# A change to a kernel

A Trainium2 kernel in raw Bass. Each change is traced through the code before it is run; then its result is given, and at the end why.

## The inputs

From the reference program:

~~~python
kernel_name = 'mk_gnn_preln_d2_gnn_r8_f61d4e'
~~~

The reference program's inputs, by name, type and shape:

~~~text
x: float32 [12500, 64]
src: int32 [212500]
dst: int32 [212500]
edge_attr_64: float32 [212500, 64]
L0_gnn_W1: float32 [128, 64]
L0_gnn_b1: float32 [64]
L0_gnn_W2: float32 [64, 64]
L0_gnn_b2: float32 [64]
L1_gnn_u: float32 [1, 16]
L1_gnn_W1a: float32 [128, 128]
L1_gnn_b1a: float32 [128]
L1_gnn_g1a: float32 [128]
L1_gnn_be1a: float32 [128]
L1_gnn_W2a: float32 [128, 128]
L1_gnn_b2a: float32 [128]
L1_gnn_W1b: float32 [192, 128]
L1_gnn_b1b: float32 [128]
L1_gnn_g1b: float32 [128]
L1_gnn_be1b: float32 [128]
L1_gnn_W2b: float32 [128, 64]
L1_gnn_b2b: float32 [64]
~~~

## The kernel

This version passes the check below. Parts that the changes do not touch are left out, as marked.

~~~python
from contextlib import ExitStack
import concourse.bass as bass
from concourse import mybir
P = 128
ALU = mybir.AluOpType
ACT = mybir.ActivationFunctionType
AX = mybir.AxisListType
F32 = mybir.dt.float32
BF16 = mybir.dt.bfloat16
I32 = mybir.dt.int32
I16 = mybir.dt.int16
BIG = 1.0e38
EPS = 1e-5
def at_least(eng, semaphore, value):
    if isinstance(value, int) and value <= 0:
        return
    eng.wait_ge(semaphore, value)
def at_least_apart(eng, semaphore, value, passed):
    at_least(eng, semaphore, value)
    if not isinstance(value, int):
        eng.sem_inc(passed, 1)
class Chain:
    def __init__(self, eng, semaphore, per_step=0):
        self.eng, self.semaphore, self.per_step = eng, semaphore, per_step
# ... lines 25 to 35 left out
    def end(self):
        assert self.n == self.per_step
def pipeline(eng, steps, unroll, stages):
    for step in range(steps + max(lag for lag, _ in stages)):
        for lag, stage in stages:
            if 0 <= step - lag < steps:
                stage((step - lag) // unroll, (step - lag) % unroll)
def gnn_kernel(nc, x, src, dst, edge_attr, W1, b1, W2, b2, W1a, b1a, g1a, be1a, W2a, b2a,
               W1b, b1b, g1b, be1b, W2b, b2b, out):
    N, C = x.shape
    E = src.shape[0]
    HID = W1a.shape[1]
    assert C == 64 and HID == 128
    J = 4
    BLK = P * J
    STEP = 2 * BLK
    CHUNK_BITS = (4 * BLK).bit_length() - 1
    assert 4 * BLK == 1 << CHUNK_BITS
    CO = 2048
    NCO = -(-E // CO)
    EP = NCO * CO
    NBLK = EP // BLK
    HB = NBLK // 2
    MID = HB * BLK
    GRP = 256
    NGRP = EP // GRP
# ... lines 62 to 67 left out
    NI_PAD = NBLK // NODE_EVERY
    assert NI <= NI_PAD
    assert FULL_NI < NI <= 128 and REST > 0 and NBLK % 8 == 0 and HB % 4 == 0
    FULL_CO = E // CO
    LAST_BLK = E // BLK
    TAIL = E - LAST_BLK * BLK
    assert LAST_BLK == NBLK - 1 and TAIL % J == 0 and TAIL > 0
    NB = 10
    NSTEP = NI // NB
    NS = 5
# ... lines 78 to 80 left out
    assert 3 * P < NBLK <= 4 * P and N < PAD_DST and NGRP <= 1024
# ... lines 82 to 91 left out
    CHUNK = 4 * BLK
    assert CHUNK == CO
    hid_edges = dram("hid_edges", (NCO, P, CHUNK))
    sum_edges = hid_edges.rearrange("k p c -> (k p c)").rearrange("(e c) -> e c", c=HID)
    stack = ExitStack()
    with stack:
        def tensor(scope, name, shape, dt=F32):
            return scope.enter_context(nc.sbuf_tensor(name, shape, dt))
        def banks(scope, name, shape, dt=F32):
            return scope.enter_context(nc.psum_tensor(name, shape, dt))
        def sem(name):
            phase_sems.append(nc.alloc_semaphore(name))
            return phase_sems[-1]
# ... lines 105 to 110 left out
        ident = tensor(stack, "ident", [P, P])
# ... lines 112 to 117 left out
        sel2 = tensor(stack, "sel2", [2, P], BF16)
# ... lines 119 to 124 left out
        src_cols = node_sums[:, src_at:src_at + NBLK * J].bitcast(I32).rearrange("p (k j) -> p k j", j=J)
        spare_at = src_at + NBLK * J
        assert NI * P >= 2 * NI * C and NI * HID >= spare_at + 4 * BLK + CO + NI
        def norm_step(chain, k, stats, small, var_made, dev_made, made, result):
            dve = chain.eng
            chain.start(k)
            for i in range(NB):
                chain.inc(nc.vector.bn_stats(stats[:, i, :], nodes[:, bass.ds(k * NB + i, 1), :].rearrange("p a c -> p (a c)")))
# ... lines 133 to 144 left out
            for i in range(NB):
                nc.vector.tensor_scalar(result(i), nodes[:, bass.ds(k * NB + i, 1), :].rearrange("p a c -> p (a c)"),
# ... lines 147 to 156 left out
        with ExitStack() as s1:
# ... lines 158 to 169 left out
            src_rows = tensor(s1, "src_rows", [P, 4, BLK], I32)
            src_rows_f = node_sums[:, spare_at:spare_at + 4 * BLK].rearrange("p (g c) -> p g c", c=BLK)
            floor_tile = node_sums[:, spare_at + 4 * BLK:spare_at + 4 * BLK + CO]
            smaller = tensor(s1, "smaller", [P, NS, GRP], BF16)
            signs = tensor(s1, "signs", [P, NS, NGRP], BF16)
            node_m = node_sums[:, spare_at + 4 * BLK + CO:spare_at + 4 * BLK + CO + NI]
# ... lines 176 to 204 left out
            ps_src = ps_first[:, 1, :].rearrange("p (j q) -> p j q", j=J)
# ... lines 206 to 227 left out
            assert P * CO // C == 1 << PIECE_BITS and NI % 2 == 0
# ... lines 229 to 232 left out
            def _(sp):
# ... lines 234 to 238 left out
                sp.dma_start(edge_dst[FULL_CO:NCO, 0:E - FULL_CO * CO],
                             dst[FULL_CO * CO:E].rearrange("(p c) -> p c", p=1)).then_inc(dst_in, 16)
# ... lines 241 to 251 left out
                def fill(r, s):
                    at_least(sp, floor_out[s], 16 * r)
                    if not (isinstance(r, int) and r == 0):
                        sp.sem_inc(filled, 1)
                    sp.dma_start(floor_v[:, bass.ds(r * 2 + s, 1), :].rearrange("p n c -> p (n c)"), floor_tile[:, :]).then_inc(floor_out[s], 16)
                pipeline(sp, FILLS, 2, [(0, fill)])
# ... lines 258 to 269 left out
            def _(pool):
# ... lines 271 to 273 left out
                nc.gpsimd.memset(ident[:, :], 0.0).then_inc(consts, 1)
                nc.gpsimd.memset(sel2[:, :], 1.0).then_inc(consts, 1)
                pool.wait_ge(consts, 2)
                nc.gpsimd.affine_select(out=ident[:, :], in_=ident[:, :], compare_op=ALU.not_equal, fill=1.0, base=0,
                                        pattern=[[-1, P]], channel_multiplier=1).then_inc(consts, 1)
                nc.gpsimd.affine_select(out=sel2[:, :], in_=sel2[:, :], compare_op=ALU.is_ge, fill=0.0, base=0,
                                        pattern=[[1, P]], channel_multiplier=-C).then_inc(consts, 1)
                pool.wait_ge(consts, 4)
                nc.gpsimd.affine_select(out=sel2[:, :], in_=sel2[:, :], compare_op=ALU.is_ge, fill=0.0, base=C - 1,
# ... lines 283 to 291 left out
                for k in range(SSTEP):
                    pool.wait_ge(group_found, k + 1)
                    at_least(pool, start_made, k - SLOTS + 1)
                    for i in range(NS):
                        col = k * NS + i
                        pool.indirect_dma_start(out=entries[:, k % SLOTS, i, :], out_offset=None, in_=dst_groups,
                                                in_offset=bass.IndirectOffsetOnAxis(ap=group_idx[:, col:col + 1], axis=0)
# ... lines 299 to 302 left out
                for h in range(NI // 2):
# ... lines 304 to 306 left out
                    for i in (h, h + NI // 2):
                        pool.indirect_dma_start(out=recv_edges, out_offset=bass.IndirectOffsetOnAxis(ap=start_idx[:, i:i + 1], axis=0),
# ... lines 309 to 312 left out
                pool.indirect_dma_start(out=mid_row[:, :], out_offset=None, in_=recv_table,
                                        in_offset=bass.IndirectOffsetOnAxis(ap=mids[:, 1:2], axis=0)).then_inc(mid_gathered, 16)
            @block.tensor
            def _(pe):
                pe.wait_ge(consts, 3)
                pe.wait_ge(firsts_made, 1)
                for g in range(CO // GRP):
                    h, at = g // HALF_CO, g % HALF_CO * NCO
                    mm = nc.tensor.transpose(ps_first[0:1, h, at:at + NCO], firsts[:, g:g + 1], ident[0:NCO, 0:NCO])
                mm.then_inc(firsts_turned, 1)
                pe.wait_ge(row_made, 2)
                for h in range(2):
                    mm = nc.tensor.matmul(ps_first[:, h, 0:NGRP // 2], ones_row[:, :], first_row[:, h * (NGRP // 2):(h + 1) * (NGRP // 2)],
                                          start=True, stop=True)
                mm.then_inc(firsts_spread, 1)
                pe.wait_ge(w_made, 1)
                def turn(r, s):
# ... lines 330 to 332 left out
                    for q in range(NB // 2):
                        mm = nc.tensor.transpose(ps_t[:, q, :], normed[:, s, 2 * q:2 * q + 2, :].rearrange("p a c -> p (a c)"), ident[:, :])
                    mm.then_inc(normed_turned, 1)
                def product(r, s):
# ... lines 337 to 340 left out
                    for i in range(NB):
                        h = (i % 2) * C
                        mm = nc.tensor.matmul(ps_ab[:, i % 2, i // 2, :], normed_t[h:h + C, s, i // 2, :], w_ab[h:h + C, :], start=True, stop=True)
                    mm.then_inc(ab_made, 1)
                pipeline(pe, NSTEP, 2, [(0, turn), (0, product)])
# ... lines 346 to 350 left out
                for g in range(4):
                    rows = min(P, NBLK - g * P)
                    pe.wait_ge(src_f_made, g + 1)
                    at_least(pe, src_made, g)
                    for j in range(J):
                        mm = nc.tensor.transpose(ps_src[:, j, 0:rows], src_rows_f[0:rows, g, j::J], ident[0:rows, 0:rows])
                    mm.then_inc(src_turned, 1)
            @block.scalar
            def _(act):
# ... lines 360 to 365 left out
                for g in range(4):
                    rows = min(P, LAST_BLK - g * P)
                    act.dma_start(src_rows[0:rows, g, :],
                                  src[g * P * BLK:(g * P + rows) * BLK].rearrange("(p c) -> p c", c=BLK)).then_inc(src_in, 16)
                act.dma_start(src_rows[LAST_BLK - 3 * P:NBLK - 3 * P, 3, 0:TAIL],
                              src[LAST_BLK * BLK:E].rearrange("(p c) -> p c", p=1)).then_inc(src_in, 16)
                act.wait_ge(firsts_ready, 2)
                def sum_signs(r, s):
                    k = r * SLOTS + s
                    at_least(act, signs_summed, NS * k)
                    for i in range(NS):
                        col = bass.ds(k * NS + i, 1)
# ... lines 378 to 391 left out
                def copy_send(r, s):
# ... lines 393 to 396 left out
                    nc.scalar.copy(send_sb[:, bass.ds(k * NB, NB), :].rearrange("p (q h) c -> p q h c", h=2),
                                   ps_ab[:, :, 0:NB // 2, C:2 * C].rearrange("p h q c -> p q h c")).then_inc(send_made, 1)
                pipeline(act, SSTEP, SLOTS, [(0, sum_signs), (2, deviation), (3, copy_turned), (4, copy_send)])
# ... lines 400 to 407 left out
            def _(dve):
                once = Chain(dve, sem("dve_once"))
                nc.vector.memset(prev_last[:, :], -1).then_inc(dst_padded, 1)
                nc.vector.memset(edge_dst[96:NCO, E - FULL_CO * CO:CO], PAD_DST).then_inc(dst_padded, 1)
                nc.vector.memset(floor_tile[:, :], -BIG).then_inc(floor_made, 1)
                nc.vector.memset(ones_row[:, :], 1.0).then_inc(row_made, 1)
                nc.vector.memset(start_f[:, NI:NI + 1], float(E)).then_inc(last_padded, 1)
# ... lines 415 to 431 left out
                def find_group(r, s):
                    k = r * SLOTS + s
                    part = bass.ds(k * NS, NS)
                    at_least(dve, signs_summed, NS * (k + 1))
                    group_chain.start(k)
                    group_chain.link(nc.vector.tensor_scalar(clamped[:, :], sign_sum[:, part], 2.0 - NGRP, 0.5, ALU.max, ALU.mult))
                    nc.vector.tensor_scalar(group_idx[:, part], clamped[:, :], NGRP / 2 - 1.0, None, ALU.add).then_inc(group_found, 1)
                    group_chain.link(nc.vector.tensor_scalar(group_f[:, part], clamped[:, :], NGRP / 2 - 1.0, None, ALU.add))
                    group_chain.end()
                def find_start(r, s):
# ... lines 442 to 445 left out
                    for i in range(NS):
                        entry_chain.inc(nc.vector.tensor_scalar(smaller[:, i, :], entries[:, s, i, :], node_f[:, bass.ds(k * NS + i, 1)], 0.0,
# ... lines 448 to 450 left out
                    nc.vector.scalar_tensor_tensor(out=start_f[:, bass.ds(k * NS, NS)], in0=group_f[:, bass.ds(k * NS, NS)],
                                                   scalar=float(GRP), in1=count[:, :], op0=ALU.mult, op1=ALU.add).then_inc(start_made, 1)
                def norm(r, s):
# ... lines 454 to 456 left out
                    if isinstance(k, int) and k == 0:
# ... lines 458 to 460 left out
                def add_bias(r, s):
# ... lines 462 to 465 left out
                    nc.vector.tensor_tensor(recv_sb[:, bass.ds(k * NB, NB), :].rearrange("p (q h) c -> p q h c", h=2),
# ... lines 467 to 470 left out
                pipeline(dve, SSTEP, SLOTS, [(0, find_group), (3, find_start), (1, norm), (4, add_bias)])
# ... lines 472 to 510 left out
                once.link(nc.vector.tensor_copy(mids_f[:, :], mids[:, :]))
                once.link(nc.vector.tensor_scalar(spans[:, :], node_f[:, :], mids_f[:, 0:1], None, ALU.is_equal))
                once.link(nc.vector.scalar_tensor_tensor(out=spans[:, :], in0=node_f[:, :], scalar=mids_f[:, 1:2],
                                                         in1=spans[:, :], op0=ALU.is_equal, op1=ALU.mult))
                nc.vector.tensor_scalar(spans_mid[:, :], spans[:, :], BIG, -BIG, ALU.mult, ALU.add)
                dve.wait_ge(src_in, 16 * 5)
                for g in range(4):
                    nc.vector.tensor_copy(src_rows_f[:, g, :], src_rows[:, g, :]).then_inc(src_f_made, 1)
                for g in range(4):
                    rows = min(P, NBLK - g * P)
                    dve.wait_ge(src_turned, g + 1)
                    nc.vector.tensor_copy(src_cols[:, g * P:g * P + rows, :],
                                          ps_src[:, :, 0:rows].rearrange("p j b -> p b j")).then_inc(src_made, 1)
# ... lines 524 to 547 stand in the diff
                                     "hidden_done", "msg_done", "max_done", "back_turned", "rows_made", "w2_clear", "w2_in"))
            fill_start = sem("fill_start")
            pool_passed, dve_passed = sem("pool_passed2"), sem("dve_passed2")
            block = s2.enter_context(nc.Block())
            @block.sync
            def _(sp):
                recv_v = recv_edges.rearrange("(k p j t) c -> p k (j t c)", p=P, j=J, t=2)
                max_v = max_edges.rearrange("(k p j t) c -> p k (j t c)", p=P, j=J, t=2)
                mask_v = same_max.rearrange("(t k c) -> t k c", t=2, k=HB)
                sp.wait_ge(w2_clear, 1)
                for h in range(2):
# ... lines 559 to 575 stand in the diff
                def gather(r, s):
                    k = r * U + s
                    at_least_apart(pool, send_turned, k - U + 1, pool_passed)
                    for t in range(2):
                        for j in range(J):
                            pool.indirect_dma_start(out=send_in[:, s, j, t, :], out_offset=None, in_=send_table,
                                                    in_offset=bass.IndirectOffsetOnAxis(ap=src_cols[:, t * HB + k, j:j + 1], axis=0)
                                                    ).then_inc(gathered[s], 16)
                pipeline(pool, HB, U, [(0, gather)])
            @block.tensor
            def _(pe):
                def message(r, s):
                    k = r * U + s
                    at_least(pe, hidden_done, k + 1)
                    at_least(pe, max_done, k)
                    nc.tensor.matmul(ps_msg[:, :], w2_twice[:, :], hidden[:, s % 2, :], start=True, stop=True).then_inc(msg_done, 1)
                def turn_back(r, s):
                    k = r * U + s
                    at_least(pe, max_done, k + 1)
                    at_least(pe, rows_made, k - 1)
                    for j in range(J):
                        mm = nc.tensor.transpose(ps_back[s % 2][:, j, :], maxima[:, s % 2, j::J], ident[:, :])
# ... lines 598 to 610 stand in the diff
                        mm = nc.tensor.transpose(ps_send[s % 2][:, j::J], send_in[:, s, j, :, :].rearrange("p t c -> p (t c)"), ident[:, :])
                    mm.then_inc(send_turned, 1)
                pe.wait_ge(w2_in, 32)
                pipeline(pe, HB, U, [(1, message), (2, turn_back), (0, turn_in)])
            @block.scalar
            def _(act):
                def copy_mask(r, s):
                    k = r * U + s
                    at_least(act, mask_spread, k + 1)
                    at_least(act, max_done, k - 1)
                    nc.scalar.copy(mask[:, s % 2, :], ps_mask[:, :]).then_inc(mask_copied, 1)
# ... lines 622 to 629 stand in the diff
                    at_least(act, msg_done, k - 1)
                    nc.scalar.activation(hidden[:, s % 2, :], joined[:, s % 2, :], ACT.Relu).then_inc(hidden_done, 1)
                pipeline(act, HB, U, [(2, copy_mask), (4, rows_out), (2, relu)])
            @block.vector
            def _(dve):
                nc.vector.memset(filled[:, 1, BLK - 1:BLK], -BIG).then_inc(fill_start, 1)
                nc.vector.memset(maxima[:, 1, BLK - 1:BLK], -BIG).then_inc(fill_start, 1)
                dve.wait_ge(fill_start, 2)
                def maximum(r, s):
                    k = r * U + s
                    at_least(dve, msg_done, k + 1)
                    at_least(dve, back_turned, k - 1)
                    at_least(dve, max_done, k)
                    nc.vector.tensor_tensor_scan(maxima[:, s % 2, :], mask[:, s % 2, :], ps_msg[:, :],
                                                 maxima[:, 1 - s % 2, BLK - 1:BLK], ALU.min, ALU.max).then_inc(max_done, 1)
                def fill(r, s):
                    k = r * U + s
                    at_least(dve, recv_turned, k + 1)
                    at_least(dve, mask_copied, k + 1)
                    at_least(dve, fill_done, k)
                    nc.vector.tensor_tensor_scan(filled[:, s % 2, :], mask[:, s % 2, :], ps_recv[s % 2][:, :],
                                                 filled[:, 1 - s % 2, BLK - 1:BLK], ALU.min, ALU.max).then_inc(fill_done, 1)
# ... lines 652 to 657 left out
                pipeline(dve, HB, U, [(1, maximum), (0, fill), (0, join)])
        end_phase()
        with ExitStack() as s3:
# ... lines 661 to 676 left out
            def _(sp):
# ... lines 678 to 680 left out
                def store(r, s):
                    k = r * 2 + s
                    at_least(sp, relu_made, k + 1)
                    sp.dma_start(table_v[:, bass.ds(k * NB, NB), :], table_rows[:, s, :, :]).then_inc(table_out[s], 16)
                pipeline(sp, NSTEP, 2, [(0, store)])
# ... lines 686 to 688 left out
            def _(pool):
                def gather(r, s):
                    k = r * 2 + s
                    at_least(pool, max_got[s], 16 * NB * r)
                    nc.gpsimd.tensor_copy(node_idx[:, s, :], end_row[:, bass.ds(k * NB, NB)]).then_inc(idx_copied, 1)
                    at_least(pool, idx_copied, k + 1)
                    at_least_apart(pool, max_used, k - 1, pool_passed)
                    for i in range(NB):
                        pool.indirect_dma_start(out=max_in[:, s, i, :], out_offset=None, in_=max_edges,
                                                in_offset=bass.IndirectOffsetOnAxis(ap=node_idx[:, s, i:i + 1], axis=0)).then_inc(max_got[s], 16)
                pipeline(pool, NSTEP, 2, [(0, gather)])
            @block.scalar
            def _(act):
                def step(r, s):
# ... lines 703 to 708 left out
                    nc.scalar.activation(norm_deg[:, bass.ds(k * NB, NB), 0:C], normed[:, s, :, :], ACT.Relu).then_inc(kept, 1)
                pipeline(act, NSTEP, 2, [(0, step)])
            @block.vector
            def _(dve):
# ... lines 713 to 715 left out
                def step(r, s):
                    k = r * 2 + s
                    cols = bass.ds(k * NB, NB)
# ... lines 719 to 726 left out
                    join_chain.link(nc.vector.tensor_tensor(with_mid[:, :, :], with_mid[:, :, :],
                                                            has_edge[:, cols].unsqueeze(2).broadcast_to([P, NB, C]), ALU.mult))
                    join_chain.link(nc.vector.tensor_tensor(nodes[:, cols, :], nodes[:, cols, :], with_mid[:, :, :], ALU.add))
                    join_chain.end()
                    at_least_apart(dve, kept, k - 1, dve_passed)
                    norm_step(norm_chain, k, stats, small, var_made, dev_made, normed_made, lambda i: normed[:, s, i, :])
                pipeline(dve, NSTEP, 2, [(0, step)])
        end_phase()
        keep = stack.enter_context(ExitStack())
        gain = tensor(keep, "gain", [P, 2])
        shift = tensor(keep, "shift", [P, 2])
        w_sum = tensor(keep, "w_sum", [P, HID])
# ... lines 739 to 748 stand in the diff
            sums = tensor(s4, "sums4", [P, 6])
            ps_pairs = [banks(s4, f"ps_pairs{b}", [P, BLK]) for b in range(2)]
            ps_hid = [banks(s4, f"ps_hid{b}", [P, BLK]) for b in range(2)]
            w2a = tensor(s4, "w2a", [P, HID])
            w2a_t = tensor(s4, "w2a_t", [P, HID])
            w1b_low = tensor(s4, "w1b_low", [P, HID])
            w1b_top = tensor(s4, "w1b_top", [C + 1, HID])
            b2a_col = tensor(s4, "b2a_col", [P, C + 1])
            w_norm = tensor(s4, "w_norm", [C + 1, HID])
            b1b_col = tensor(s4, "b1b_col", [P, 1])
            node_in = tensor(s4, "node_in", [P, 2, C + 1])
            node_t = tensor(s4, "node_t", [C + 1, 2, P])
            ps_node_t = banks(s4, "ps_node_t", [P, P])
            ps_node_h = banks(s4, "ps_node_h", [P, P])
# ... lines 763 to 771 stand in the diff
            pool_passed, dve_passed = sem("pool_passed4"), sem("dve_passed4")
            block = s4.enter_context(nc.Block())
            @block.sync
            def _(sp):
                attr_v = edge_attr[0:LAST_BLK * BLK, :].rearrange("(k p j) c -> p k (j c)", p=P, j=J)
                hid_v = hid_edges.rearrange("k p c -> p k c")
                sp.dma_start(w1a[:, :], W1a).then_inc(w_in, 16)
                with nc.allow_non_contiguous_dma(reason="one element per partition"):
                    for n, v in enumerate((b1a, g1a, be1a)):
                        sp.dma_start(vec[:, n:n + 1], v.rearrange("(p a) -> p a", a=1)).then_inc(w_in, 16)
                sp.dma_start(w2a[:, :], W2a).then_inc(prep_in, 16)
                sp.dma_start(w1b_low[:, :], W1b[C:C + HID, :]).then_inc(prep_in, 16)
                sp.wait_ge(cleared, 2)
                sp.dma_start(w1b_top[0:C, :], W1b[0:C, :]).then_inc(prep_in, 16)
                with nc.allow_non_contiguous_dma(reason="one element per partition"):
                    sp.dma_start(b2a_col[:, C:C + 1], b2a.rearrange("(p a) -> p a", a=1)).then_inc(prep_in, 16)
# ... lines 788 to 807 stand in the diff
                    k = r * U + s
                    at_least_apart(pool, turned, k - U + 1, pool_passed)
                    for j in range(J):
                        pool.indirect_dma_start(out=pairs[:, s, j, 0:C], out_offset=None, in_=norm_table,
                                                in_offset=bass.IndirectOffsetOnAxis(ap=src_cols[:, k, j:j + 1], axis=0)
                                                ).then_inc(gathered[s], 16)
                pipeline(pool, NBLK, U, [(0, gather)])
            @block.tensor
            def _(pe):
                def turn(r, s):
                    k = r * U + s
                    at_least(pe, edge_copied, k + 1)
                    at_least(pe, gathered[s], 16 * J * (r + 1))
                    at_least(pe, copied, k - 1)
                    for j in range(J):
                        mm = nc.tensor.transpose(ps_pairs[s % 2][:, j::J], pairs[:, s, j, :], ident[:, :])
                    mm.then_inc(turned, 1)
                def product(r, s):
                    k = r * U + s
                    at_least(pe, copied, k + 1)
                    at_least(pe, hid_made, k - 1)
                    nc.tensor.matmul(ps_hid[s % 2][:, :], w1a[:, :], pairs_t[:, s % 2, :], start=True, stop=True).then_inc(multiplied, 1)
                def turn_node(r, s):
# ... lines 831 to 835 left out
                    nc.tensor.transpose(ps_node_t[0:C + 1, :], node_in[:, q, :], ident[:, :]).then_inc(node_turned, 1)
                def product_node(r, s):
# ... lines 838 to 841 left out
                    if not (isinstance(i, int) and i > NI):
# ... lines 843 to 845 left out
                nc.tensor.transpose(ps_node_t[:, :], w2a[:, :], ident[:, :]).then_inc(w_turned, 1)
                pe.wait_ge(w_copied, 1)
                nc.tensor.matmul(ps_node_h[:, :], w2a_t[:, :], w1b_low[:, :], start=True, stop=True).then_inc(w_multiplied, 1)
                nc.tensor.matmul(ps_node_t[0:C + 1, :], b2a_col[:, :], w1b_low[:, :], start=True, stop=True).then_inc(w_multiplied, 1)
                pe.wait_ge(w_ready, 2)
                pe.wait_ge(w_in, 64)
                pipeline(pe, NBLK, U, [(0, turn), (1, product), (0, turn_node), (NODE_EVERY, product_node)])
            @block.scalar
            def _(act):
                def copy(r, s):
                    k = r * U + s
                    at_least(act, turned, k + 1)
                    at_least(act, multiplied, k - 1)
# ... lines 859 to 867 stand in the diff
                    i, q = r * (U // NODE_EVERY) + s // NODE_EVERY, s // NODE_EVERY
                    at_least(act, node_turned, i - 1)
                    nc.scalar.copy(node_in[:, q, :], norm_deg[:, bass.ds(i, 1), :].rearrange("p a c -> p (a c)")).then_inc(node_taken, 1)
                def copy_node(r, s):
                    if s % NODE_EVERY:
                        return
                    i, q = r * (U // NODE_EVERY) + s // NODE_EVERY, s // NODE_EVERY
                    at_least(act, node_turned, i + 1)
                    at_least(act, node_multiplied, i - 1)
                    nc.scalar.copy(node_t[:, q, :], ps_node_t[0:C + 1, :]).then_inc(node_copied, 1)
                def bias_node(r, s):
                    if s % NODE_EVERY:
# ... lines 880 to 882 left out
                    if isinstance(i, int) and i >= NI:
                        return
                    nc.scalar.activation(hid2[:, bass.ds(i * P, P)], ps_node_h[:, :], ACT.Identity, bias=b1b_col[:, 0:1]).then_inc(node_made, 1)
                def prepare():
                    act.wait_ge(w_turned, 1)
                    nc.scalar.copy(w2a_t[:, :], ps_node_t[:, :]).then_inc(w_copied, 1)
                    act.wait_ge(w_multiplied, 2)
                    nc.scalar.copy(w_sum[:, :], ps_node_h[:, :]).then_inc(w_ready, 1)
                def take_node_first(r, s):
                    if r == 0 and s == H:
                        prepare()
                    take_node(r, s)
                pipeline(act, NBLK, U, [(0, take_node_first), (H - 1, copy_edge), (H, copy), (H, copy_node), (U, bias_node)])
                act.wait_ge(root_ready, 1)
                nc.scalar.activation(sums[:, 3:4], sums[:, 2:3], ACT.Sqrt).then_inc(root_made, 1)
            @block.vector
            def _(dve):
# ... lines 900 to 907 stand in the diff
                    nc.vector.bn_stats(stats[:, bass.ds(k, 1), :].rearrange("p a q -> p (a q)"), part[:, 0:valid]).then_inc(stats_made, 1)
                nc.vector.memset(w1b_top[:, :], 0.0).then_inc(cleared, 1)
                nc.vector.memset(b2a_col[:, :], 0.0).then_inc(cleared, 1)
                dve.wait_ge(w_multiplied, 2)
                nc.vector.tensor_tensor(w_norm[:, :], ps_node_t[0:C + 1, :], w1b_top[:, :], ALU.add).then_inc(w_ready, 1)
                dve.wait_ge(w_in, 64)
                pipeline(dve, NBLK, U, [(0, finish)])
                dve.wait_ge(stats_made, NBLK)
                affine_of_norm(Chain(dve, sem("affine4")), root_ready, root_made, stats[:, :, :].rearrange("p k q -> p (k q)"),
                               sums, gain[:, 0:1], shift[:, 0:1], vec[:, 1:2], vec[:, 2:3])
        end_phase()
        with ExitStack() as s5:
            U = 12
            R = 3
            HR = 4
            JS = CHUNK // P
            HALF = CHUNK // 2
            CHUNKS = EP // CHUNK
            hid = tensor(s5, "hid5", [P, HR, CHUNK])
            masks = tensor(s5, "masks5", [NCO, CO], BF16)
            row_of = tensor(s5, "row_of", [P, P], BF16)
            total = tensor(s5, "total", [P, 2, CHUNK])
            rows = tensor(s5, "rows5", [P, R, JS * HID])
            ps_mask = [banks(s5, f"ps_mask5_{b}", [P, HALF]) for b in range(2)]
            ps_back = [banks(s5, f"ps_back5_{b}", [P, HALF]) for b in range(2)]
            loaded = [sem(f"loaded5_{i}") for i in range(HR)]
            stored = [sem(f"stored5_{i}") for i in range(R)]
            begun, masks_in, mask_spread, relu_done, sum_done, back_turned, rows_made = (
                sem(n + "5") for n in ("begun", "masks_in", "mask_spread", "relu_done", "sum_done", "back_turned", "rows_made"))
# ... lines 937 to 939 left out
            def _(sp):
                hid_v = hid_edges.rearrange("k p c -> p k c")
                sum_v = sum_edges.rearrange("(k p j) c -> p k (j c)", p=P, j=JS)
                def load(r, s):
                    k = r * U + s
                    at_least(sp, sum_done, 2 * (k - HR + 1))
                    sp.dma_start(hid[:, s % HR, :], hid_v[:, bass.ds(k, 1), :].rearrange("p a f -> p (a f)")).then_inc(loaded[s % HR], 16)
                    if isinstance(k, int) and k == 0:
                        sp.dma_start(masks[:, :], same_sum.rearrange("(p c) -> p c", c=CO)).then_inc(masks_in, 16)
                def confirm(r, s):
                    sp.wait_ge(stored[s % R], 16 * (r * (U // R) + s // R + 1))
                    sp.sem_inc(chunks_out, 1)
                def store(r, s):
                    k = r * U + s
                    at_least(sp, rows_made, 2 * (k + 1))
                    sp.dma_start(sum_v[:, bass.ds(k, 1), :].rearrange("p a f -> p (a f)"), rows[:, s % R, :]).then_inc(stored[s % R], 16)
                pipeline(sp, CHUNKS, U, [(5, store), (0, load), (8, confirm)])
            @block.gpsimd
            def _(pool):
                for i in range(NI):
# ... lines 960 to 962 left out
                    pool.indirect_dma_start(out=sum_in[:, i, :], out_offset=None, in_=sum_edges,
                                            in_offset=bass.IndirectOffsetOnAxis(ap=end_idx[:, i:i + 1], axis=0)).then_inc(sums_got, 16)
                pool.wait_ge(sums_got, 16 * NI)
            @block.tensor
            def _(pe):
                def spread(r, s, h):
# ... lines 969 to 973 left out
                    one_row = row_of[0:NCO, bass.ds(k, 1)].broadcast_to([NCO, P])
                    for a in range(0, HALF, BLK):
                        mm = nc.tensor.matmul(ps_mask[h][:, a:a + BLK], one_row, masks[:, h * HALF + a:h * HALF + a + BLK], start=True, stop=True)
                    mm.then_inc(mask_spread, 1)
                def turn_back(r, s, h):
# ... lines 979 to 981 left out
                    at_least(pe, rows_made, 2 * k + h - 1)
                    for j in range(JS // 2):
                        mm = nc.tensor.transpose(ps_back[h][:, j * P:(j + 1) * P], total[:, s % 2, h * (JS // 2) + j::JS], ident[:, :])
                    mm.then_inc(back_turned, 1)
                pe.wait_ge(begun, 2)
                pe.wait_ge(masks_in, 16)
                pipeline(pe, CHUNKS, U, [(0, lambda r, s: spread(r, s, 0)), (1, lambda r, s: turn_back(r, s, 0)),
                                         (0, lambda r, s: spread(r, s, 1)), (1, lambda r, s: turn_back(r, s, 1))])
            @block.scalar
            def _(act):
                def relu(r, s, h):
                    if h == 0:
                        at_least(act, loaded[s % HR], 16 * (r * (U // HR) + s // HR + 1))
                    part = hid[:, s % HR, h * HALF:(h + 1) * HALF]
                    nc.scalar.activation(part, part, ACT.Relu, bias=shift[:, 0:1], scale=gain[:, 0:1]).then_inc(relu_done, 1)
                def rows_out(r, s, h):
                    k = r * U + s
                    at_least(act, back_turned, 2 * k + h + 1)
                    if h == 0:
                        at_least(act, stored[s % R], 16 * (r * (U // R) + s // R))
                    nc.scalar.copy(rows[:, s % R, h * HALF:(h + 1) * HALF], ps_back[h][:, :]).then_inc(rows_made, 1)
                pipeline(act, CHUNKS, U, [(0, lambda r, s: relu(r, s, 0)), (2, lambda r, s: rows_out(r, s, 0)),
                                          (0, lambda r, s: relu(r, s, 1)), (2, lambda r, s: rows_out(r, s, 1))])
            @block.vector
            def _(dve):
                nc.vector.memset(total[:, 1, CHUNK - 1:CHUNK], 0.0).then_inc(begun, 1)
                nc.vector.tensor_copy(row_of[:, :], ident[:, :]).then_inc(begun, 1)
                dve.wait_ge(begun, 2)
                def running_sum(r, s, h):
                    k = r * U + s
                    at_least(dve, mask_spread, 2 * k + h + 1)
# ... lines 1013 to 1016 left out
                    before = total[:, 1 - s % 2, CHUNK - 1:CHUNK] if h == 0 else total[:, s % 2, HALF - 1:HALF]
                    part = slice(h * HALF, (h + 1) * HALF)
                    nc.vector.tensor_tensor_scan(total[:, s % 2, part], ps_mask[h][:, :], hid[:, s % HR, part],
                                                 before, ALU.mult, ALU.add).then_inc(sum_done, 1)
                pipeline(dve, CHUNKS, U, [(0, lambda r, s: running_sum(r, s, 0)), (0, lambda r, s: running_sum(r, s, 1))])
        end_phase()
        with ExitStack() as s6:
            NC = 5
            STEPS = NI // NC
            assert N // (NC * P) == STEPS - 1 and N - (STEPS - 1) * NC * P > NC * P // 2
# ... lines 1027 to 1041 left out
            (w_in, sum_scaled, sums_turned, sum_copied, multiplied, hid_made, stats_made, root_ready, root_made, affine_ready,
             relu_done, out_multiplied, partial_made, result_made) = (
                sem(n + "6") for n in ("w_in", "sum_scaled", "sums_turned", "sum_copied", "multiplied", "hid_made", "stats_made",
# ... lines 1045 to 1049 left out
            def _(sp):
# ... lines 1051 to 1055 left out
                full = N // (NC * P)
                rest = (N - full * NC * P) // P
                out_v = out[0:full * NC * P, :].rearrange("(i p) c -> p i c", p=P)
                def store(r, s):
                    k = r * Q + s
                    at_least(sp, result_made, k + 1)
                    if isinstance(k, int) and k == full:
                        sp.dma_start(out[full * NC * P:FULL_NI * P, :].rearrange("(i p) c -> p i c", p=P), result[:, s, 0:rest, :]).then_inc(out_done[s], 16)
                        sp.dma_start(out[FULL_NI * P:N, :], result[0:REST, s, rest, :]).then_inc(out_done[s], 16)
                    else:
                        sp.dma_start(out_v[:, bass.ds(k * NC, NC), :], result[:, s, :, :]).then_inc(out_done[s], 16)
                pipeline(sp, STEPS, Q, [(0, store)])
                for s in range(Q):
                    sp.wait_ge(out_done[s], 16 * (STEPS // Q + (s == full % Q)))
            @block.gpsimd
            def _(pool):
                def scale(r, s):
                    k = r * 2 + s
                    at_least_apart(pool, sums_turned, k - 1, pool_passed)
                    nc.gpsimd.tensor_tensor(sum_kept[:, s, :, :], sum_in[:, bass.ds(k * NC, NC), :],
                                            has_edge[:, bass.ds(k * NC, NC)].unsqueeze(2).broadcast_to([P, NC, HID]), ALU.mult).then_inc(sum_scaled, 1)
                pipeline(pool, STEPS, 2, [(0, scale)])
            @block.tensor
            def _(pe):
                def turn(r, s):
# ... lines 1081 to 1083 left out
                    for i in range(NC):
                        mm = nc.tensor.transpose(ps_turned[s][:, i * P:(i + 1) * P], sum_kept[:, s, i, :], ident[:, :])
                    mm.then_inc(sums_turned, 1)
                def product(r, s):
                    k = r * 2 + s
                    at_least(pe, sum_copied, k + 1)
                    at_least(pe, hid_made, k - 1)
                    for a, b in ((0, 512), (512, NC * P)):
                        mm = nc.tensor.matmul(ps_hid[s][:, a:b], w_sum[:, :], sum_t[:, s, a:b], start=True, stop=True)
                    mm.then_inc(multiplied, 1)
                pipeline(pe, STEPS, 2, [(0, turn), (1, product)])
                pe.wait_ge(w_in, 16 * 4)
                def last_product(r, s):
# ... lines 1097 to 1099 left out
                    for i in range(NC):
                        mm = nc.tensor.matmul(ps_out[s][:, i, :], active[:, s, i, :], w2b[:, :], start=True, stop=True)
                    mm.then_inc(out_multiplied, 1)
                pipeline(pe, STEPS, Q, [(0, last_product)])
            @block.scalar
            def _(act):
                def copy_sum(r, s):
# ... lines 1107 to 1109 left out
                    nc.scalar.copy(sum_t[:, s, :], ps_turned[s][:, 0:NC * P]).then_inc(sum_copied, 1)
                pipeline(act, STEPS, 2, [(0, copy_sum)])
# ... lines 1112 to 1114 left out
                def relu(r, s):
                    k = r * Q + s
                    at_least(act, out_multiplied, k - Q + 1)
                    nc.scalar.activation(active[:, s, :, :].rearrange("p i q -> p (i q)"), hid2[:, bass.ds(k * NC * P, NC * P)], ACT.Relu,
                                         bias=shift[:, 1:2], scale=gain[:, 1:2]).then_inc(relu_done, 1)
                pipeline(act, STEPS, Q, [(0, relu)])
            @block.vector
            def _(dve):
                def finish(r, s):
                    k = r * 2 + s
                    at_least(dve, multiplied, k + 1)
                    part = hid2[:, bass.ds(k * NC * P, NC * P)]
                    nc.vector.tensor_tensor(part, ps_hid[s][:, 0:NC * P], part, ALU.add).then_inc(hid_made, 1)
                    at_least_apart(dve, hid_made, k + 1, dve_passed)
                    valid = N - (STEPS - 1) * NC * P if isinstance(k, int) and k == STEPS - 1 else NC * P
                    half = NC * P // 2
                    nc.vector.bn_stats(stats[:, bass.ds(2 * k, 1), :].rearrange("p a q -> p (a q)"), part[:, 0:half]).then_inc(stats_made, 1)
                    nc.vector.bn_stats(stats[:, bass.ds(2 * k + 1, 1), :].rearrange("p a q -> p (a q)"), part[:, half:valid]).then_inc(stats_made, 1)
                pipeline(dve, STEPS, 2, [(0, finish)])
# ... lines 1134 to 1138 left out
                def partial_step(r, s):
# ... lines 1140 to 1142 left out
                    nc.vector.tensor_tensor(partial[:, s, :, :], ps_out[s][:, 0:NC, :], nodes[:, bass.ds(k * NC, NC), :], ALU.add).then_inc(partial_made, 1)
# ... lines 1144 to 1149 left out
                pipeline(dve, STEPS, Q, [(0, partial_step), (1, result_step)])
# ... lines 1151 to 1172 left out
~~~

## The check

Each version is built for the chip and then run in the instruction-level simulator with its race detector on. The run must end, and the outputs must be finite and agree with the reference within bounds. A version can fail by a data race, a semaphore race, a deadlock, NaN or inf, wrong values, a read of memory that it has not written, or a refusal by the build. The simulator fills memory that was never written with NaN and refuses most reads of bytes that still belong to an earlier tile.

## Change 1, to the kernel above

~~~diff
--- before.py
+++ after.py
@@ -524,24 +524,26 @@
         end_phase()
         with ExitStack() as s2:
             U = 4
-            recv_in = tensor(s2, "recv_in", [P, U, J, 2 * C])
-            mask_in = tensor(s2, "mask_in", [2, U, BLK], BF16)
+            G = 4
+            recv_in = tensor(s2, "recv_in", [P, 2, G, J, 2 * C])
+            mask_in = tensor(s2, "mask_in", [2, 2, G, BLK], BF16)
             send_in = tensor(s2, "send_in", [P, U, J, 2, C])
             mask = tensor(s2, "mask", [P, 2, BLK])
             filled = tensor(s2, "filled", [P, 2, BLK])
             joined = tensor(s2, "joined", [P, 2, BLK])
             hidden = tensor(s2, "hidden", [P, 2, BLK])
             maxima = tensor(s2, "maxima", [P, 2, BLK])
-            max_rows = tensor(s2, "max_rows", [P, U, J * 2 * C])
+            max_rows = tensor(s2, "max_rows", [P, 2, G, J * 2 * C])
             w2_twice = tensor(s2, "w2_twice", [P, P])
             ps_recv = [banks(s2, f"ps_recv{b}", [P, BLK]) for b in range(2)]
             ps_send = [banks(s2, f"ps_send{b}", [P, BLK]) for b in range(2)]
             ps_mask = banks(s2, "ps_mask", [P, BLK])
             ps_msg = banks(s2, "ps_msg", [P, BLK])
             ps_back = [banks(s2, f"ps_back{b}", [P, J, P]) for b in range(2)]
-            loaded = [sem(f"loaded{i}") for i in range(U)]
+            loaded = [sem(f"loaded{i}") for i in range(2)]
             gathered = [sem(f"gathered{i}") for i in range(U)]
-            stored = [sem(f"stored{i}") for i in range(U)]
+            stored = [sem(f"stored{i}") for i in range(2)]
+            assert HB % G == 0
             (recv_turned, mask_spread, mask_copied, send_turned, fill_done, join_done, hidden_done, msg_done, max_done,
              back_turned, rows_made, w2_clear, w2_in) = (
                 sem(n) for n in ("recv_turned", "mask_spread", "mask_copied", "send_turned", "fill_done", "join_done",
@@ -559,17 +561,23 @@
                     sp.dma_start(w2_twice[h * C:(h + 1) * C, h * C:(h + 1) * C], W2).then_inc(w2_in, 16)
                 def load(r, s):
                     k = r * U + s
-                    at_least(sp, recv_turned, k - U + 1)
-                    sp.dma_start(recv_in[:, s, :, :].rearrange("p j c -> p (j c)"), recv_v[:, bass.ds(k, 1), :].rearrange("p a f -> p (a f)")).then_inc(loaded[s], 16)
-                    at_least(sp, mask_spread, k - U + 1)
-                    sp.dma_start(mask_in[:, s, :], mask_v[:, bass.ds(k, 1), :].rearrange("t a c -> t (a c)")).then_inc(loaded[s], 16)
+                    if k % G:
+                        return
+                    slot = k // G % 2
+                    at_least(sp, recv_turned, k - G)
+                    sp.dma_start(recv_in[:, slot, :, :, :].rearrange("p g j c -> p g (j c)"), recv_v[:, k:k + G, :]).then_inc(loaded[slot], 16)
+                    at_least(sp, mask_spread, k - G)
+                    sp.dma_start(mask_in[:, slot, :, :], mask_v[:, k:k + G, :]).then_inc(loaded[slot], 16)
                 def store(r, s):
                     k = r * U + s
+                    if k % G != G - 1:
+                        return
+                    first, slot = k - G + 1, k // G % 2
                     at_least(sp, rows_made, k + 1)
-                    sp.dma_start(max_v[:, bass.ds(k, 1), :].rearrange("p a f -> p (a f)"), max_rows[:, s, :]).then_inc(stored[s], 16)
-                pipeline(sp, HB, U, [(0, load), (3, store)])
-                for s in range(U):
-                    sp.wait_ge(stored[s], 16 * (HB // U))
+                    sp.dma_start(max_v[:, first:k + 1, :], max_rows[:, slot, :, :]).then_inc(stored[slot], 16)
+                pipeline(sp, HB, U, [(0, load), (G, store)])
+                for q in range(2):
+                    sp.wait_ge(stored[q], 16 * (HB // G // 2))
             @block.gpsimd
             def _(pool):
                 nc.gpsimd.memset(w2_twice[:, :], 0.0).then_inc(w2_clear, 1)
@@ -598,13 +606,13 @@
                     mm.then_inc(back_turned, 1)
                 def turn_in(r, s):
                     k = r * U + s
-                    at_least(pe, loaded[s], 32 * (r + 1))
+                    at_least(pe, loaded[k // G % 2], 32 * (k // G // 2 + 1))
                     at_least(pe, fill_done, k - 1)
                     for j in range(J):
-                        mm = nc.tensor.transpose(ps_recv[s % 2][:, j::J], recv_in[:, s, j, :], ident[:, :])
+                        mm = nc.tensor.transpose(ps_recv[s % 2][:, j::J], recv_in[:, k // G % 2, k % G, j, :], ident[:, :])
                     mm.then_inc(recv_turned, 1)
                     at_least(pe, mask_copied, k)
-                    nc.tensor.matmul(ps_mask[:, :], sel2[:, :], mask_in[:, s, :], start=True, stop=True).then_inc(mask_spread, 1)
+                    nc.tensor.matmul(ps_mask[:, :], sel2[:, :], mask_in[:, k // G % 2, k % G, :], start=True, stop=True).then_inc(mask_spread, 1)
                     at_least(pe, gathered[s], 16 * 2 * J * (r + 1))
                     at_least(pe, join_done, k - 1)
                     for j in range(J):
@@ -622,8 +630,8 @@
                 def rows_out(r, s):
                     k = r * U + s
                     at_least(act, back_turned, k + 1)
-                    at_least(act, stored[s], 16 * r)
-                    nc.scalar.copy(max_rows[:, s, :], ps_back[s % 2][:, :, :].rearrange("p j q -> p (j q)")).then_inc(rows_made, 1)
+                    at_least(act, stored[k // G % 2], 16 * (k // G // 2))
+                    nc.scalar.copy(max_rows[:, k // G % 2, k % G, :], ps_back[s % 2][:, :, :].rearrange("p j q -> p (j q)")).then_inc(rows_made, 1)
                 def relu(r, s):
                     k = r * U + s
                     at_least(act, join_done, k + 1)
@@ -739,10 +747,11 @@
         with ExitStack() as s4:
             U = 8
             H = U // 2
-            edge_in = tensor(s4, "edge_in", [P, U, J, C])
+            EG, G = 4, 8
+            edge_in = tensor(s4, "edge_in", [P, 2, EG, J, C])
             pairs = tensor(s4, "pairs", [P, U, J, 2 * C])
             pairs_t = tensor(s4, "pairs_t", [P, 2, BLK])
-            hid = tensor(s4, "hid", [P, U // 4, 4, BLK])
+            hid = tensor(s4, "hid", [P, 2, G, BLK])
             stats = tensor(s4, "stats4", [P, NBLK, 6])
             w1a = tensor(s4, "w1a", [P, HID])
             vec = tensor(s4, "vec4", [P, 3])
@@ -763,9 +772,10 @@
             cleared, prep_in, w_turned, w_copied, w_multiplied, w_ready, node_taken, node_turned, node_copied, node_multiplied, node_made = (
                 sem(n + "4") for n in ("cleared", "prep_in", "w_turned", "w_copied", "w_multiplied", "w_ready", "node_taken", "node_turned", "node_copied",
                                        "node_multiplied", "node_made"))
-            loaded = [sem(f"loaded4_{i}") for i in range(U)]
+            loaded = [sem(f"loaded4_{i}") for i in range(2)]
             gathered = [sem(f"gathered4_{i}") for i in range(U)]
-            stored = [sem(f"stored4_{i}") for i in range(U // 4)]
+            stored = [sem(f"stored4_{i}") for i in range(2)]
+            assert NBLK % (2 * G) == 0
             w_in, turned, copied, multiplied, hid_made, stats_made, root_ready, root_made = (
                 sem(n + "4") for n in ("w_in", "turned", "copied", "multiplied", "hid_made", "stats_made", "root_ready", "root_made"))
             edge_copied = sem("edge_copied")
@@ -788,20 +798,26 @@
                     sp.dma_start(b1b_col[:, :], b1b.rearrange("(p a) -> p a", a=1)).then_inc(prep_in, 16)
                 def load(r, s):
                     k = r * U + s
-                    at_least(sp, edge_copied, k - U + 1)
-                    if isinstance(k, int) and k == LAST_BLK:
-                        sp.dma_start(edge_in[0:TAIL // J, s, :, :].rearrange("p j c -> p (j c)"), edge_attr[LAST_BLK * BLK:E, :].rearrange("(p j) c -> p (j c)", j=J)).then_inc(loaded[s], 16)
-                    else:
-                        sp.dma_start(edge_in[:, s, :, :].rearrange("p j c -> p (j c)"), attr_v[:, bass.ds(k, 1), :].rearrange("p a f -> p (a f)")).then_inc(loaded[s], 16)
+                    if k % EG:
+                        return
+                    slot = k // EG % 2
+                    at_least(sp, edge_copied, k - EG)
+                    full = min(EG, LAST_BLK - k)
+                    sp.dma_start(edge_in[:, slot, 0:full, :, :].rearrange("p g j c -> p g (j c)"), attr_v[:, k:k + full, :]).then_inc(loaded[slot], 16)
+                    if full < EG:
+                        sp.dma_start(edge_in[0:TAIL // J, slot, full, :, :].rearrange("p j c -> p (j c)"),
+                                     edge_attr[LAST_BLK * BLK:E, :].rearrange("(p j) c -> p (j c)", j=J)).then_inc(loaded[slot], 16)
                 def store(r, s):
-                    if s % 4 != 3:
-                        return
-                    at_least(sp, hid_made, r * U + s + 1)
-                    sp.dma_start(hid_v[:, bass.ds(r * (U // 4) + s // 4, 1), :].rearrange("p a f -> p (a f)"),
-                                 hid[:, s // 4, :, :].rearrange("p b q -> p (b q)")).then_inc(stored[s // 4], 16)
-                pipeline(sp, NBLK, U, [(0, load), (5, store)])
-                for q in range(U // 4):
-                    sp.wait_ge(stored[q], 16 * (NBLK // U))
+                    k = r * U + s
+                    if k % G != G - 1:
+                        return
+                    slot = k // G % 2
+                    at_least(sp, hid_made, k + 1)
+                    sp.dma_start(hid_v[:, (k + 1 - G) // 4:(k + 1) // 4, :],
+                                 hid[:, slot, :, :].rearrange("p b q -> p (b q)").rearrange("p (h f) -> p h f", f=CHUNK)).then_inc(stored[slot], 16)
+                pipeline(sp, NBLK, U, [(0, load), (G, store)])
+                for q in range(2):
+                    sp.wait_ge(stored[q], 16 * (NBLK // G // 2))
             @block.gpsimd
             def _(pool):
                 def gather(r, s):
@@ -859,9 +875,9 @@
                     nc.scalar.copy(pairs_t[:, s % 2, :], ps_pairs[s % 2][:, :]).then_inc(copied, 1)
                 def copy_edge(r, s):
                     k = r * U + s
-                    at_least(act, loaded[s], 16 * (r + 1))
+                    at_least(act, loaded[k // EG % 2], 16 * (k // EG // 2 + 1 + (k == LAST_BLK)))
                     at_least(act, turned, k - U + 1)
-                    nc.scalar.copy(pairs[:, s, :, C:2 * C], edge_in[:, s, :, :]).then_inc(edge_copied, 1)
+                    nc.scalar.copy(pairs[:, s, :, C:2 * C], edge_in[:, k // EG % 2, k % EG, :, :]).then_inc(edge_copied, 1)
                 def take_node(r, s):
                     if s % NODE_EVERY:
                         return
@@ -900,8 +916,8 @@
                 def finish(r, s):
                     k = r * U + s
                     at_least(dve, multiplied, k + 1)
-                    at_least(dve, stored[s // 4], 16 * r)
-                    part = hid[:, s // 4, s % 4, :]
+                    at_least(dve, stored[k // G % 2], 16 * (k // G // 2))
+                    part = hid[:, k // G % 2, k % G, :]
                     nc.vector.tensor_scalar(part, ps_hid[s % 2][:, :], vec[:, 0:1], None, ALU.add).then_inc(hid_made, 1)
                     at_least_apart(dve, hid_made, k + 1, dve_passed)
                     valid = TAIL if isinstance(k, int) and k == LAST_BLK else BLK
~~~

### Trace

1. The hunks, in order.
- Phase 2 tensors: `recv_in` becomes [P,2,G,J,2C], `mask_in` [2,2,G,BLK] and `max_rows` [P,2,G,512], with G=4. `loaded` and `stored` shrink from four semaphores to two.
- Phase 2 sync: `load` and `store` move four blocks per DMA, the store lag becomes G, and the final waits change.
- Phase 2 PE and ACT: `turn_in` and `rows_out` index by `k // G % 2, k % G`.
- Phase 4 tensors: `edge_in` becomes [P,2,EG=4,J,C] and `hid` [P,2,G=8,BLK], with two `loaded` and two `stored`, and `assert NBLK % (2 * G) == 0`.
- Phase 4 sync: `load` moves four blocks, with a second DMA for the tail. `store` moves eight blocks.
- Phase 4 ACT `copy_edge` and DVE `finish`: new slots and counts.

2. Space. In phase 2, `recv_in` goes 8 to 16 KiB, `max_rows` 8 to 16 and `mask_in` 4 to 8. The phase's own tensors come to about 68 KiB. In phase 4, `edge_in` stays at 8 KiB and `hid` goes 16 to 32. With `pairs` 16, `pairs_t` 4, `stats4` NBLK*24 B (9 to 12 KiB) and about 5 of small tensors, the sum is 74 to 77 KiB. Phase 5 sits over the same `stack` and `keep` tensors with `hid5` 32, `total` 16, `rows5` 24 and `masks5` 4, about 76 KiB, and it builds. Neither sum is near the 208 KiB usable unless the persistent part is very large, and phase 5 bounds that.

3. Phase 2 loads. Do they overwrite a live slot? At k=0 and k=4 the waits are for 0 or less. At k=8 (slot 0) the wait is `recv_turned` >= 4, which means blocks 0..3, the former owners, are turned. In the middle, k=96 needs 92, so blocks 88..91 of the same slot are done. The last group follows the same formula. `mask_spread` guards `mask_in` alike.

4. Phase 2 load counts. Each group posts 16 for `recv_in` and 16 for `mask_in` on `loaded[slot]`. `turn_in` waits for `32 * (k // G // 2 + 1)`: k=0..3 wait for 32 on slot 0, k=4..7 for 32 on slot 1, k=8..11 for 64. Every wait asks for the total of all DMAs issued so far on that slot. The next pair is issued only after PE has passed the earlier group's waits, since `recv_turned` reports it. Unambiguous.

5. Phase 2 store. `rows_out` at k=8 waits for `stored[0]` >= 16, the store of blocks 0..3. SP issues that at step 7, after `rows_made` >= 4. ACT's `rows_out(3)` runs at its step 7, behind `copy_mask(5)`, which needs group 1. SP loaded group 1 at step 4. In general the store of group g at step 4g+7 needs only loads up to step 4g+4, so there is no cycle. The source slice `max_rows[:, slot]` and the target `max_v[:, first:k+1, :]` both have shape [P,4,512].

6. Do the final waits `16 * (HB // G // 2)` fit both slots? That needs an even number of groups, HB%8==0. The phase 4 assert NBLK%16==0 implies it. Whether NBLK is a multiple of 16 depends on E; the old assert gives only a multiple of 8. This remains a build risk that this step does not settle.

7. Phase 4 hid store. At k=7, `hid_made` >= 8, and chunks 0:2 come from slot 0. At k=15, chunks 2:4 come from slot 1. `finish(16)` waits for `stored[0]` >= 16. SP reaches the store of 7 at step 15, after loading edge groups at steps 0, 4, 8 and 12. `finish(7)` needs pair products whose look-ahead on ACT is `copy_edge(8)`, from the group loaded at step 8. No cycle. The shape [P,2,2048] matches on both sides.

8. Phase 4 edge loads, ordinary groups. At k=8, `edge_copied` >= 4 frees slot 0. `copy_edge` k=0..3 wait for `loaded[0]` >= 16, and k=8..11 for 32. One DMA is posted per group, and the next on the slot comes only after the copies. Closed by `at_least(sp, edge_copied, k - EG)`.

9. Phase 4, last group. Let k0 = NBLK-4. Since `LAST_BLK == NBLK - 1`, `full = min(4, 3) = 3`. SP issues the DMA of three full blocks with `then_inc(loaded[slot], 16)`. Next, with no wait between, it issues the tail DMA into `edge_in[0:TAIL // J, slot, 3]` on the same `loaded[slot]`. With m = k0//4//2, the semaphore stands at 16m before both and 16m+32 after. The waits on ACT are:
- k0, k0+1 and k0+2: `16 * (m + 1 + 0)` = 16m+16.
- LAST_BLK: 16m+32.

Can the first three waits be met by the tail DMA, or by a mixture? The tail moves fewer bytes and may run on a different number of engines. The Trainium skill on DMA says that completion is not FIFO per issuing engine, and that two DMAs in flight sharing one semaphore can let a wait pass before the earlier one has landed. So 16m+16 can be the tail's whole increment, or part of each, while blocks k0..k0+2 still hold old or partial edges.

10. Does anything else order them? `at_least(act, turned, k - U + 1)` concerns the `pairs` slot and says nothing of this load. `edge_copied` is counted by ACT itself. SP waits on nothing between the two issues. The old code had one DMA per block on `loaded[s]`, so there was no such mixture. Nothing closes the question.

11. Tail bytes. Partitions from TAIL//J up in `edge_in[:, slot, 3]` keep block LAST_BLK-8, written by the group two before. That is written memory of the same tensor, and `valid = TAIL` keeps it out of the statistics.

12. Weighing. Phase 2 traces clean. Step 6, which does not settle NBLK, leaves a small chance of an assert at build. The last edge group contains a wait of 16m+16 that either of two unordered DMA increments can meet, on every schedule as far as the ordering goes. The race detector should report it as a semaphore race; the unordered read of `edge_in` is its consequence and would be the alternative label. Values might well come out right if the larger DMA finishes first, but the check includes races. The forecast is a semaphore race on `loaded4_*`.

Verdict before the run: it fails with a semaphore race (chance of passing: 12 in 100).

### Result

The version failed with a semaphore race.

~~~text
SemaphoreRace: Activation (I-31959) waits for semaphore $112 loaded4_1 >= 832, which can be met by SP (I-18584) (incremented it to 832) and also by SP (I-18585) (incremented it to 848): on hardware the wait may pass after either.
~~~

## Trying a fix

Step 9 found this fault. On `loaded4_1`, 832 is 16m+16 with m=51, the wait before blocks 412 to 414; SP's I-18584 and I-18585 are the full-block and tail DMAs. Each of those waits must count both increments, 848, as block 415's already does.

~~~diff
--- before.py
+++ after.py
@@ -876,5 +876,5 @@
                 def copy_edge(r, s):
                     k = r * U + s
-                    at_least(act, loaded[k // EG % 2], 16 * (k // EG // 2 + 1 + (k == LAST_BLK)))
+                    at_least(act, loaded[k // EG % 2], 16 * (k // EG // 2 + 1 + (k // EG == LAST_BLK // EG)))
                     at_least(act, turned, k - U + 1)
                     nc.scalar.copy(pairs[:, s, :, C:2 * C], edge_in[:, k // EG % 2, k % EG, :, :]).then_inc(edge_copied, 1)
~~~

All four blocks of the last group now wait for 848, the total of every DMA on `loaded4_1`, so neither increment can stand in for the other. SP issues both DMAs with no wait between them, so no deadlock arises, and earlier groups keep their counts. No space changes. The remaining risk is a fault in the end of phase 4 or in later phases, which the first message may have hidden; phase 5's printed lines are unchanged. Chance of passing: 92 in 100.

The patched version passed the check.

The run confirms that the waits for both increments end the semaphore race and that no later fault shows; the patched version was not run on a chip. The patch cures the fault. It gives up one overlap: ACT's copies of blocks 412 to 414 now wait for the tail as well. "must count both increments" is too strong: a semaphore of the tail's own would also do.

## Why change 1 failed

The deciding rule is in the message, and the Trainium skill's DMA page agrees: completion is not FIFO per issuing engine, and DMAs in flight that share a semaphore can fill each other's count. A chip could be harmed too (not run): ACT could copy what blocks 404 to 406 left in the slot. The earlier kernel issued one DMA per block on `loaded[s]`, and `edge_copied` held back the next one there.

The trace in hindsight. The forecast was right. Step 9 decided it, and step 10 rightly found no wait between the two issues. Step 6 left open whether NBLK is a multiple of 16. The message's 832 gives NBLK = 416, which is 26 * 16, so the assert holds and HB = 208 gives 52 groups, 26 per slot. Step 2 did not total the persistent tensors, whose lines are partly left out, and leaned on phase 5; the space doubt is settled by the version having been built and run. The deadlock questions of steps 5 and 7 are settled by the patched version passing with the same loads and stores.

To carry over. When DMAs are batched and a remainder needs a second DMA, check that no wait asks for an intermediate count of a semaphore both raise while in flight. Wait for the full total of both, give the remainder its own semaphore, or issue the second DMA only after the first one's full increment has arrived or after the wait that does not count the second has passed.
